# A change to a kernel

A Trainium2 kernel in raw Bass. Each change is traced through the code before it is run; then its result is given, and at the end why.

## The inputs

From the reference program:

~~~python
kernel_name = 'mk_perceiver_d2_seqx_r4_086a09'
~~~

The reference program's inputs, by name, type and shape:

~~~text
x: float32 [4, 256, 256]
ctx_1024: float32 [4, 4096, 256]
_lenS2: int32 [4]
L0_xattn_ln_gamma: float32 [256]
L0_xattn_ln_beta: float32 [256]
L0_xattn_w_q: float32 [256, 1024]
L0_xattn_w_kv: float32 [256, 2048]
L0_xattn_w_out: float32 [1024, 256]
L0_xattn_b_out: float32 [256]
L0_xattn_gate: float32 [1]
L0_attn_w_qkv: float32 [256, 768]
L0_attn_b_qkv: float32 [768]
L0_attn_w_out: float32 [256, 256]
L0_attn_b_out: float32 [256]
L0_ffn_w1s: float32 [256, 1024]
L0_ffn_w2s: float32 [256, 1024]
L0_ffn_w3s: float32 [1024, 256]
L0_ffn_W1: float32 [8, 256, 1024]
L0_ffn_W2: float32 [8, 256, 1024]
L0_ffn_W3: float32 [8, 1024, 256]
L0_ffn_Wg: float32 [256, 8]
L1_xattn_Wq: float32 [256, 256]
L1_xattn_Wk: float32 [256, 256]
L1_xattn_Wv: float32 [256, 256]
L1_xattn_Wo: float32 [256, 256]
L1_attn_W_qkv: float32 [256, 768]
L1_attn_W_proj: float32 [256, 256]
L1_attn_b_proj: float32 [256]
L1_attn_lambda_q1: float32 [8]
L1_attn_lambda_k1: float32 [8]
L1_attn_lambda_q2: float32 [8]
L1_attn_lambda_k2: float32 [8]
L1_attn_subln_w: float32 [16]
L1_ffn_gate_w: float32 [32, 256]
L1_ffn_e_bias: float32 [32]
L1_ffn_up_w: float32 [32, 128, 256]
L1_ffn_down_w: float32 [32, 256, 128]
L1_ffn_shared_up_w: float32 [512, 256]
L1_ffn_shared_down_w: float32 [256, 512]
~~~

## The kernel

This version passes the check below. Parts that the changes do not touch are left out, as marked.

~~~python
from contextlib import ExitStack
import numpy as np
import concourse.bass as bass
from concourse import mybir
F32 = mybir.dt.float32
F32R = mybir.dt.float32r
I32 = mybir.dt.int32
ALU = mybir.AluOpType
ACT = mybir.ActivationFunctionType
AX = mybir.AxisListType
P = 128
B = 4
SQ = 256
SK = 4096
D = 256
KD = D // P
TOK = B * SQ
NT = TOK // P
EPS = 1e-5
class Scope:
# ... lines 21 to 26 left out
    def sem(self, name, ahead=0):
        handle = self.nc.alloc_semaphore(name=f"{self.prefix}_{name}")
        if self.start + ahead:
            self.nc.gpsimd.sem_inc(handle, self.start + ahead)
        return handle
def normalize_and_transpose(nc, name, x, xT, ident, affine=None, twice=False):
    with nc.cleanup_on_exit(), ExitStack() as stack:
# ... lines 34 to 59 left out
        def _(dve):
# ... lines 61 to 65 left out
            for n in range(norms):
# ... lines 67 to 77 left out
                last = n == norms - 1
# ... lines 79 to 85 left out
                if last and affine is not None:
                    dve.wait_ge(affine_in, 32)
                    for t in range(NT):
                        step(dve.tensor_tensor(xn[:, t, :], xn[:, t, :], gb[:, 0, :], ALU.mult))
                        dve.tensor_tensor(xn[:, t, :], xn[:, t, :], gb[:, 1, :], ALU.add).then_inc(xn_ready, 1)
# ... lines 91 to 108 left out
def project_queries(nc, name, w, xT, inner, scale, q_high, q_low):
    blocks = inner // P
    halves = TOK // 512
    with nc.cleanup_on_exit(), ExitStack() as stack:
        s = Scope(nc, stack, name)
        wq = s.sb("wq", [P, KD, inner])
        high = [s.sb(f"high{i}", [P, 512], F32R) for i in range(2)]
        low = [s.sb(f"low{i}", [P, 512], F32R) for i in range(2)]
# ... lines 117 to 128 left out
        def _(sp):
            sp.dma_start(wq[:, :, :], w.rearrange("(k p) n -> p k n", p=P)).then_inc(w_in, 16)
            for n, (m, h) in enumerate(units):
                rows, cols = slice(m * P, (m + 1) * P), slice(h * 512, (h + 1) * 512)
                sp.wait_ge(high_ready, n + 1)
                sp.dma_start(q_high[rows, cols], high[n % 2][:, :].bitcast(F32)).then_inc(high_out[n % 2], 16)
                sp.wait_ge(low_ready, n + 1)
                sp.dma_start(q_low[rows, cols], low[n % 2][:, :].bitcast(F32)).then_inc(low_out[n % 2], 16)
# ... lines 137 to 150 left out
        def _(act):
            for n in range(len(units)):
# ... lines 153 to 159 left out
                act.activation(high[n % 2][:, :], qs[n % 2][:, :], ACT.Copy).then_inc(high_ready, 1)
        @block.vector
        def _(dve):
            for n in range(len(units)):
# ... lines 164 to 166 left out
                dve.tensor_tensor(low[n % 2][:, :], qs[n % 2][:, :], high[n % 2][:, :].bitcast(F32),
                                  ALU.subtract).then_inc(low_ready, 1)
PAIRS = 8
CH = SK // P
# ... lines 171 to 177 stand in the diff
    SLOTS = 4
    HB = CH // 2
    SUMS = CH - 1
    with nc.cleanup_on_exit(), ExitStack() as stack:
        s = Scope(nc, stack, "wa", 1)
        land = [s.sb(f"land{i}", [P, KD, 512]) for i in range(2)]
        stage = [s.sb(f"stage{i}", [P, 2, KD, 512], F32R) for i in range(2)]
        ctx = [s.sb(f"ctx{i}", [P, 2, KD, 512], F32R) for i in range(SLOTS)]
        k_land = s.sb("k_land", [P, KD, P])
        v_land = s.sb("v_land", [P, KD, 2 * P])
        w_k = [s.sb(f"w_k{i}", [P, 2, KD, P], F32R) for i in range(2)]
        w_v = s.sb("w_v", [P, 2, KD, 2 * P], F32R)
        keys = [s.sb(f"keys{h}", [P, SK], F32R) for h in range(2)]
        keys_one = [s.sb(f"keys_one{h}", [P, SK], F32R) for h in range(2)]
# ... lines 192 to 197 stand in the diff
        mrow = s.sb("mrow", [P, 4])
        msplit = s.sb("msplit", [P, 4, 2], F32R)
        o_raw = s.sb("o_raw", [P, SQ])
        rden = s.sb("rden", [P, SQ])
        o_sb = s.sb("o_sb", [P, SQ])
        ps_s = [s.ps(f"ps_s{i}", [P, 512]) for i in range(2)]
        ps_m = s.ps("ps_m", [P, 2, 512])
        ps_k = s.ps("ps_k", [P, 512])
        ps_v = [s.ps(f"ps_v{i}", [P, 2, 2 * P]) for i in range(2)]
        ps_o = s.ps("ps_o", [P, 512])
        land_in = [s.sem(f"land_in{i}") for i in range(2)]
        stored = [s.sem(f"stored{i}") for i in range(2)]
# ... lines 210 to 217 stand in the diff
        s_ready, exp_done, pv_done, summed = (s.sem(n) for n in ("s_ready", "exp_done", "pv_done", "summed"))
        m_done, m_taken, m_link, msplit_ready = (s.sem(n) for n in ("m_done", "m_taken", "m_link", "msplit_ready"))
        mT_done, mrow_ready = s.sem("mT_done"), s.sem("mrow_ready")
        den_done, rden_ready, o_copied, o_ready = (s.sem(n) for n in ("den_done", "rden_ready", "o_copied", "o_ready"))
# ... lines 222 to 224 left out
        def schedule(fori, start, body, end):
            start()
            body(0, 0, settle=False)
            body(0, 1)
            with fori(1, 12) as j:
                body(j, 0)
                body(j, 1)
            with fori(12, 15) as j:
                body(j, 0, produce=False)
                body(j, 1, produce=False)
            body(15, 0, produce=False, more=False)
            body(15, 1, produce=False, prepare=False)
# ... lines 237 to 251 stand in the diff
                    sp.dma_start(qh[slot][half * DH:(half + 1) * DH, :, :].bitcast(F32),
                                 q_high[rows, cols].rearrange("(h d) n -> d h n", h=2)).then_inc(q_in, 16)
                for h in range(2):
                    sp.dma_start(ql[slot][h * DH:(h + 1) * DH, h, :].bitcast(F32),
                                 q_low[bass.ds(i * P + h * DH, DH), cols]).then_inc(q_in, 16)
# ... lines 257 to 267 left out
            def stream(b, k):
                sp.dma_start(ctx[k % SLOTS][:, :, :, :].rearrange("p a k n -> p (a k n)").bitcast(F32),
                             ctx_split[bass.ds((b * CG + k) * P, P), :]).then_inc(ctx_in[k % SLOTS], 16)
            def start():
                sp.wait_ge(fixed, 1 + 4)
# ... lines 273 to 280 stand in the diff
                    if k + 2 < CG:
                        fetch(0, k + 2, k + 2, k % 2)
                    arrived(0, k, k // 2 + 1)
                    if k >= SLOTS:
# ... lines 285 to 291 stand in the diff
                g = a + 1
                turn = wrap and late == 1
                if late == 0 and more:
                    value_weights(j + 1, 0 if wrap else jj + 1)
                if produce:
                    fetch(b + 1, 2 * jj + late, CG + a, late)
                for k in range(CG if prepare else 0):
                    if k < SLOTS and late == 0:
                        sp.wait_ge(vproj_done, 1 + j * HB + 2 * (k + SLOTS) + 2)
                    elif k < SLOTS:
                        sp.wait_ge(kproj_done, 1 + a * CG + k + SLOTS + 1)
                    elif late == 1 and k > SLOTS:
                        sp.wait_ge(vproj_done, 1 + (j + 1) * HB + 2 * (k - SLOTS) + 2)
                    else:
                        sp.wait_ge(kproj_done, 1 + g * CG + k - SLOTS + 1)
                    if turn and k in (0, 1, CG - 1):
                        arrived(b + 1, k, CG // 2 if k != 1 else CG // 2 - 1)
                    stream(b + 1 if turn else b, k)
                    if k == 2:
# ... lines 311 to 317 stand in the diff
                        if settle:
                            leave(a - 1)
                if not prepare:
                    leave(a - 1)
            def body(b, jj, wrap, **how):
                half_body(b, jj, 0, wrap, **how)
                half_body(b, jj, 1, wrap, **how)
            def leave(a):
# ... lines 326 to 332 stand in the diff
            body(0, 3, True)
            with sp.Fori(1, 3) as b:
                with sp.Fori(0, 3) as jj:
                    body(b, jj, False)
                body(b, 3, True)
            with sp.Fori(0, 3) as jj:
                body(3, jj, False, produce=False)
            half_body(3, 3, 0, True, produce=False, more=False)
            half_body(3, 3, 1, True, produce=False, prepare=False)
            leave(G - 1)
# ... lines 343 to 348 stand in the diff
                for h in range(2):
                    out = ps_s[c % 2][:, h * SQ:(h + 1) * SQ]
                    pe.matmul(out, keys[h][:, cols], qh[slot][:, h, :], start=True, stop=False)
                    ins = pe.matmul(out, keys_one[h][:, cols], ql[slot][:, h, :], start=False, stop=True)
                ins.then_inc(s_ready, 1)
            def weigh(a, j, slot, m):
                pe.wait_ge(exp_done, 1 + a * CH + 2 * m + 2)
                pe.wait_ge(v_ready, 1 + j * HB + m + 1)
                if m == 0:
                    pe.wait_ge(o_copied, 1 + a)
                for c in (2 * m, 2 * m + 1):
                    for h in range(2):
                        col = slot * P + h * DH
                        ins = pe.matmul(ps_o[h * DH:(h + 1) * DH, 0:SQ], values[:, c, col:col + DH],
                                        probs[:, c % R, h * SQ:(h + 1) * SQ], start=(c == 0), stop=(c == CH - 1))
# ... lines 364 to 371 stand in the diff
                    for part, of in ((0, 0), (0, 1), (1, 0)):
                        ins = pe.matmul(ps_k[:, :], w_k[slot][:, part, c, :], ctx[k % SLOTS][:, of, c, :],
                                        start=(n == 0), stop=(n == 3 * KD - 1))
                        n += 1
# ... lines 376 to 383 stand in the diff
                    cols = slice((hb % 2 * 2 + i) * P, (hb % 2 * 2 + i + 1) * P)
                    n = 0
                    for c in range(KD):
                        for part, of in ((0, 0), (1, 0), (0, 1)):
                            ins = pe.matmul(ps_v[hb % 2][:, i, :], ctx[k % SLOTS][:, of, c, cols], w_v[:, part, c, :],
                                            start=(n == 0), stop=(n == 3 * KD - 1))
                            n += 1
                ins.then_inc(vproj_done, 1)
            def maximum(g, slot, k, half):
                if k == 0 and half == 0:
                    pe.wait_ge(q_in, 1 + g * 64 + 64)
                    pe.wait_ge(mrow_ready, 1 + g * 2)
                if half == 0:
                    pe.wait_ge(kh_ready, 1 + (g * CG + k) * 2 + 2)
                pe.wait_ge(m_taken, 1 + (g * CG + k) * 2 + half)
                for h in range(2):
                    r = slice(h * DH, (h + 1) * DH)
                    ins = pe.matmul(ps_m[:, h, :], qh[slot][r, h, half * P:(half + 1) * P], keys[h][r, k * 512:(k + 1) * 512],
                                    start=True, stop=True)
                ins.then_inc(m_done, 1)
            def turn_maximum(g):
                pe.wait_ge(msplit_ready, 1 + g + 1)
                for h in range(2):
                    base = DH * (1 - h)
                    for half in range(2):
                        ins = pe.matmul(ps_m[base:base + 2, 0, half * P:(half + 1) * P], msplit[:, 2 * half + h, :].bitcast(F32),
                                        ident[:, :], start=True, stop=True)
# ... lines 411 to 421 stand in the diff
                for k in range(CG):
                    project_keys(0, 0, k)
                    project_values(0, 2 * k)
                    project_values(0, 2 * k + 1)
                    if k:
                        maximum(0, 0, k - 1, 0)
                        maximum(0, 0, k - 1, 1)
                maximum(0, 0, CG - 1, 0)
                maximum(0, 0, CG - 1, 1)
                turn_maximum(0)
            def body(j, late, produce=True, settle=True, prepare=True, more=True):
                a = 2 * j + late
                g, slot, other = a + 1, late, 1 - late
# ... lines 435 to 437 left out
                for k in range(CG):
# ... lines 439 to 446 left out
                    if prepare and k == 1 and settle:
                        pe.wait_ge(rden_ready, 1 + a)
                    if prepare and k:
                        maximum(g, other, k - 1, 0)
                    scores(a, slot, 4 * k + 2)
# ... lines 452 to 472 stand in the diff
                act.wait_ge(land_in[i], 1 + 16 * (n // 2 + 1))
                act.wait_ge(stored[i], 1 + 16 * (n // 2))
                act.activation(stage[i][:, 0, :, :], land[i][:, :, :], ACT.Copy).then_inc(high_ready, 1)
            def take_keys(g, k):
                act.wait_ge(kproj_done, 1 + g * CG + (k + 1))
                cols = slice(k * 512, (k + 1) * 512)
                for h in range(2):
                    r = slice(h * DH, (h + 1) * DH)
                    act.activation(keys[h][r, cols], ps_k[r, :], ACT.Copy).then_inc(kh_ready, 1)
                for h in range(2):
# ... lines 483 to 493 stand in the diff
                act.activation(probs[:, c % R, :], ps_s[c % 2][:, :], ACT.Exp).then_inc(exp_done, 1)
            def take_maximum(g, slot):
                act.wait_ge(mT_done, 1 + g + 1)
                for h in range(2):
                    base = DH * (1 - h)
                    act.activation(ql[slot][base:base + 2, h, :], ps_m[base:base + 2, 0, 0:SQ], ACT.Copy).then_inc(mrow_ready, 1)
            def start():
                for n in range(3):
                    split(n, n % 2)
                for k in range(CG):
                    take_keys(0, k)
# ... lines 505 to 516 stand in the diff
                        take_keys(g, k)
                if prepare:
                    take_maximum(g, 1 - late)
            schedule(act.Fori, start, body, lambda: None)
        @block.vector
        def _(dve):
            def split_low(n, i):
# ... lines 524 to 544 stand in the diff
            def take_low(g, k):
                for h in range(2):
                    hi, lo = slice(h * DH, (h + 1) * DH), slice((1 - h) * DH, (2 - h) * DH)
                    dve.wait_ge(kh_ready, 1 + (g * CG + k) * 2 + (h + 1))
                    dve.tensor_tensor(keys[h][lo, k * 512:(k + 1) * 512], ps_k[hi, :],
                                      keys[h][hi, k * 512:(k + 1) * 512].bitcast(F32),
                                      ALU.subtract).then_inc(kl_ready, 1)
            def take_values(q, hb, old):
                dve.wait_ge(vproj_done, 1 + q * HB + hb + 1)
                if old:
                    dve.wait_ge(pv_done, 1 + (2 * q - 1) * HB + hb + 1)
                dve.tensor_copy(values[:, 2 * hb:2 * hb + 2, :], ps_v[hb % 2][:, :, :]).then_inc(v_ready, 1)
            def finish_maximum(g):
                dve.wait_ge(m_taken, 1 + g * (2 * CG) + 2 * CG)
# ... lines 559 to 563 left out
                dve.scalar_tensor_tensor(msplit[:, :, 1], mrow[:, :], -1.0, msplit[:, :, 0].bitcast(F32),
                                         ALU.mult, ALU.subtract).then_inc(msplit_ready, 1)
            def copy_out(a):
# ... lines 567 to 572 stand in the diff
                dve.wait_ge(rden_ready, 1 + a + 1)
                dve.wait_ge(o_copied, 1 + a + 1)
                dve.wait_ge(o_stored, 1 + 16 * a)
                dve.tensor_tensor(o_sb[:, :], o_raw[:, :], rden[:, :], ALU.mult).then_inc(o_ready, 1)
            def start():
                for i in range(2):
                    dve.memset(ql[i][:, :, :].bitcast(F32), 0.0).then_inc(fixed, 1)
# ... lines 580 to 587 stand in the diff
                    take_low(0, k)
                    take_values(0, 2 * k, False)
                    take_values(0, 2 * k + 1, False)
                    if k:
                        take_maximum(0, k - 1, 0)
# ... lines 593 to 600 stand in the diff
            def body(j, late, produce=True, settle=True, prepare=True, more=True):
                a = 2 * j + late
                g = a + 1
                if settle:
                    divide(a - 1)
                for k in range(CG):
# ... lines 607 to 613 left out
                    if prepare:
                        take_low(g, k)
                    if prepare and late and k >= 1:
# ... lines 617 to 626 stand in the diff
                        take_values(j + 1, HB - 2, True)
                    take_maximum(g, CG - 1, 1)
                    finish_maximum(g)
# ... lines 630 to 634 left out
        def _(pool):
            def add(a, c, first):
                pool.wait_ge(exp_done, 1 + a * CH + c + 1)
                if c == 1:
                    if not first:
                        pool.wait_ge(den_done, 1 + a)
                    pool.tensor_tensor(acc[:, :], probs[:, 0, :], probs[:, 1, :], ALU.add).then_inc(summed, 1)
# ... lines 642 to 651 stand in the diff
    with nc.cleanup_on_exit(), ExitStack() as stack:
        s = Scope(nc, stack, name)
        w_sb = s.sb("w_sb", [P, blocks, D])
# ... lines 655 to 696 left out
        def _(dve):
# ... lines 698 to 702 left out
            for t in range(NT):
# ... lines 704 to 706 left out
                if bias is not None:
                    dve.tensor_tensor(y[t % 2][:, :], pp[t % 2][:, 0:D], bias_sb[:, :], ALU.add).then_inc(step, 1)
# ... lines 709 to 712 left out
                dve.scalar_tensor_tensor(x[:, t, :], y[t % 2][:, :], scale, x[:, t, :],
                                         ALU.mult, ALU.add).then_inc(added, 1)
def narrow_attention(nc, ctxT, w_k, w_v, lens, q_high, q_low, o_out, ident, consts):
    DH = 16
# ... lines 717 to 720 left out
    CR = 4
    VP = 8
    with nc.cleanup_on_exit(), ExitStack() as stack:
# ... lines 724 to 741 left out
        probs = s.sb("probs", [P, RING, 2, 2 * SQ])
# ... lines 743 to 753 left out
        ps_m = [s.ps(f"ps_m{i}", [P, 512]) for i in range(2)]
# ... lines 755 to 757 left out
        kproj_done = s.sem("kproj_done")
        vproj_done = s.sem("vproj_done", CR - 1)
# ... lines 760 to 767 left out
        exp_done = s.sem("exp_done", 2)
        pv_done = s.sem("pv_done", UN)
        m_done = s.sem("m_done")
        m_taken = s.sem("m_taken", 1)
        m_link = s.sem("m_link")
        msplit_ready, mT_done, mrow_ready = s.sem("msplit_ready"), s.sem("mT_done"), s.sem("mrow_ready")
        ov_ready, summed, rden_ready = s.sem("ov_ready"), s.sem("summed"), s.sem("rden_ready")
        o_ready, o_free = s.sem("o_ready"), s.sem("o_free")
        o_stored = nc.alloc_semaphore(name="na_o_stored")
        block = stack.enter_context(nc.Block())
        CONSTS = 10
        def schedule(fori, project, body):
            with fori(0, B) as b:
                project(b)
                body(None, b * PAIRS)
                with fori(0, PAIRS - 1) as i:
                    body(b * PAIRS + i, b * PAIRS + i + 1)
                body(b * PAIRS + (PAIRS - 1), None)
# ... lines 786 to 790 left out
        def _(sp):
# ... lines 792 to 801 left out
            with sp.Fori(0, B) as b:
                for k in range(CG):
                    sp.wait_ge(vproj_done, 1 + b * CG + k)
# ... lines 805 to 807 left out
                with sp.Fori(0, PAIRS) as i:
# ... lines 809 to 811 left out
                    for h in range(2):
                        for part, src in enumerate((q_high, q_high, q_low)):
                            r = h * KR + part * DH
                            sp.dma_start(q_max[r:r + DH, h, :].bitcast(F32),
                                         src[bass.ds(i * (2 * DH) + h * DH, DH), bass.ds(b * SQ, SQ)]).then_inc(qmax_in, 16)
        @block.tensor
        def _(pe):
            def project(b):
                for k in range(CG):
                    pe.wait_ge(ctx_in[k % CR], 1 + b * (16 * CG // CR) + (16 * (k // CR) + 16))
                    for m in range(2):
                        pe.wait_ge(masked, b * (2 * CG) + (2 * k + m + 2))
                        if k == 0:
                            pe.wait_ge(k_ready, 1 + b * (PAIRS * CG))
# ... lines 826 to 849 left out
            def weigh(g, u):
                pe.wait_ge(exp_done, 1 + g * UN + (u + 3))
                if u == 0:
                    pe.wait_ge(values_ready, 1 + g * 4 + 4)
                    pe.wait_ge(o_ready, 1 + g)
                for c in range(2):
                    for h in range(2):
                        r = W * (2 * c + h)
                        ins = pe.matmul(ps_o[r:r + W, 0, :], values[:, 2 * u + c, h, :],
                                        probs[:, u % RING, c, h * SQ:(h + 1) * SQ],
                                        start=(u == 0), stop=(u == UN - 1), tile_position=(0, r))
                ins.then_inc(pv_done, 1)
# ... lines 862 to 873 left out
            def maximum(g, k, j):
                if j == 0:
                    pe.wait_ge(k_ready, 1 + g * CG + (k + 1))
                pe.wait_ge(m_taken, 1 + (g * CG + k) * 4 + j)
                pe.matmul(ps_m[j % 2][:, :], q_max[0:ROWS, j // 2, (j % 2) * P:(j % 2 + 1) * P],
                          keys[0:ROWS, k * 512:(k + 1) * 512], start=True, stop=True).then_inc(m_done, 1)
            def body(ga, gp):
# ... lines 881 to 920 left out
        def _(act):
# ... lines 922 to 942 left out
            def body(ga, gp):
# ... lines 944 to 974 left out
        def _(dve):
# ... lines 976 to 999 left out
            def body(ga, gp):
# ... lines 1001 to 1034 left out
        def _(pool):
# ... lines 1036 to 1043 left out
            def body(ga, gp):
# ... lines 1045 to 1118 left out
def self_attention(nc, name, qkv, o_rows, ident, head_rows, minus_lam=None):
    DV = 16
# ... lines 1121 to 1125 left out
    RS = 4
    TURN, WEIGH = 2, 3
    scale = float(DK) ** -0.5
    with nc.cleanup_on_exit(), ExitStack() as stack:
# ... lines 1130 to 1140 left out
        probs = [s.sb(f"probs{i}", [P, 2, 2 * P]) for i in range(RS)]
# ... lines 1142 to 1156 left out
        rden_ready = s.sem("rden_ready")
# ... lines 1158 to 1196 left out
        def _(pe):
            def prepare(g, j):
# ... lines 1199 to 1222 left out
            def weigh(b, u):
                j, v = divmod(u, UG)
                hp, qh = divmod(v, 2)
                pe.wait_ge(copied[u % 2], 1 + b * UG + (u // 2 + 1))
                if v == 0:
                    pe.wait_ge(o_taken[1 - j], 1 + b + j)
                for h in range(2):
                    for kh in range(2):
                        ins = pe.matmul(out[:, qh, 2 * hp + h, :], probsT[u % 2][:, 2 * h + kh, :],
                                        v_of(j, kh, 2 * hp + h), start=(kh == 0), stop=(kh == 1))
                ins.then_inc(pv_done, 1)
# ... lines 1234 to 1246 left out
        def _(act):
# ... lines 1248 to 1254 left out
            def prepare(g, j, b):
# ... lines 1256 to 1259 left out
            def exponents(b, u):
                j, v = divmod(u, UG)
                act.wait_ge(nm_ready, 1 + b * U + (u + 1 + RS))
                act.wait_ge(turned, 1 + b * U + (u + 1))
                if v == 0:
                    act.wait_ge(o_taken[j], 1 + b)
                for h in range(2):
                    ins = act.activation(probs[u % RS][:, h, :], ps_s[u % RS][:, h, :], ACT.Exp,
                                         bias=nm[u % RS][:, h:h + 1], scale=scale,
                                         accum_out=den[j][:, v % 2, 2 * (v // 2) + h:2 * (v // 2) + h + 1])
                ins.then_inc(exp_ready, 1)
# ... lines 1271 to 1291 left out
        def _(dve):
            def maximum(b, u):
                dve.wait_ge(s_ready, 1 + b * U + (u + 1))
                dve.wait_ge(nm_ready, 1 + b * U + (u + 1))
                dve.tensor_reduce(mx[u % RS][:, :], ps_s[u % RS][:, :, :], AX.X, ALU.max).then_inc(mx_ready, 1)
                dve.wait_ge(mx_ready, 1 + b * U + (u + 1))
                dve.wait_ge(exp_ready, 1 + b * U + (u + 1))
                dve.tensor_scalar(nm[u % RS][:, :], mx[u % RS][:, :], -scale, None, ALU.mult).then_inc(nm_ready, 1)
# ... lines 1300 to 1337 left out
        def _(pool):
            def prepare(g, j, b):
# ... lines 1340 to 1386 left out
def head_rms(nc, rows, weight):
    DV = 16
    DOWN, LIMIT = 2.0 ** -32, 2.0 ** 66
    TOO_BIG = 2.0 ** 128 * DOWN * DOWN
    G = NT * D // DV
# ... lines 1392 to 1437 left out
def route(nc, name, xT, w_gate, weights, rev_index, bias=None):
# ... lines 1439 to 1529 left out
def gated_experts(nc, xT, w1, w2, w3, weights, x):
    E, _, INTER = w1.shape
    IB = INTER // P
    TH = TOK // 512
    HALF = IB // 2
    WIDE = HALF * P
    PIECES = 2 * KD + 2
    RH = 4
    LAG = 2
    with nc.cleanup_on_exit(), ExitStack() as stack:
        s = Scope(nc, stack, "ge", 1)
        land = [[s.sb(f"land{h}_{j}", [P, KD, WIDE]) for j in range(2)] + [s.sb(f"land{h}_2", [P, HALF, D])]
                for h in range(2)]
        high = [[s.sb(f"high{h}_{j}", [P, KD, WIDE], F32R) for j in range(2)]
                + [s.sb(f"high{h}_2", [P, HALF, D], F32R)] for h in range(2)]
        low = [[s.sb(f"low{h}_{j}", [P, KD, WIDE], F32R) for j in range(2)]
# ... lines 1546 to 1556 left out
        w_high = [s.sem(f"w_high{i}") for i in range(2)]
        w_low = [s.sem(f"w_low{i}") for i in range(2)]
# ... lines 1559 to 1574 left out
        def splits(e, n, more):
            if 1 <= n <= PIECES:
                return ((e, 1, n - 1),)
            if more and U // 2 + 2 <= n < U:
                first = (n - U // 2 - 2) * PIECES // (U // 2 - 2)
# ... lines 1580 to 1600 left out
        def _(pe):
            def first(e, n):
# ... lines 1603 to 1650 left out
        def _(dve):
            def split_weights(e, half, i):
                dve.wait_ge(w_in[half], 1 + e * 48 + 48)
                dve.wait_ge(y_done, 1 + RH + e * U - (U // 2 if half == 0 else 0))
                dve.tensor_copy(piece(high, half, i), piece(land, half, i)).then_inc(w_high[half], 1)
# ... lines 1656 to 1661 left out
            def take_low(e, n):
                dve.wait_ge(hh_ready, 1 + e * U + (n + 1))
                dve.tensor_tensor(h_low[n % RH][:, :], hidden[n % RH][:, :], h_high[n % RH][:, :].bitcast(F32),
                                  ALU.subtract).then_inc(hl_ready, 1)
            def add(e, th):
# ... lines 1667 to 1672 left out
                for i in range(4):
                    t = 4 * th + i
                    dve.scalar_tensor_tensor(x[:, t, :], ps_y[:, t, :], weight[:, t:t + 1], x[:, t, :],
                                             ALU.mult, ALU.add).then_inc(added, 1)
# ... lines 1677 to 1687 left out
            dve.tensor_tensor(x_low[:, :, :], xT[:, :, :], x_high[:, :, :].bitcast(F32), ALU.subtract).then_inc(x_split, 1)
            dve.wait_ge(w_in[0], 1 + 48)
            for i in range(PIECES):
                dve.tensor_copy(piece(high, 0, i), piece(land, 0, i)).then_inc(w_high[0], 1)
            each_expert(dve.Fori, expert)
        @block.gpsimd
        def _(pool):
            def split_weights(e, half, i):
                pool.wait_ge(w_high[half], 1 + e * PIECES + (i + 1))
                pool.tensor_tensor(piece(low, half, i), piece(land, half, i), piece(high, half, i).bitcast(F32),
                                   ALU.subtract).then_inc(w_low[half], 1)
# ... lines 1699 to 1705 left out
def squared_experts(nc, xT, up, down, weights, x):
    E = up.shape[0]
    TH = TOK // 512
    with nc.cleanup_on_exit(), ExitStack() as stack:
# ... lines 1710 to 1765 left out
        def _(dve):
            def add(e, n):
# ... lines 1768 to 1773 left out
                for i in range(4):
                    t = 4 * (n % 2) + i
                    dve.scalar_tensor_tensor(x[:, t, :], ps_y[n % 2][:, i, :], weight[:, t:t + 1], x[:, t, :],
                                             ALU.mult, ALU.add).then_inc(added, 1)
# ... lines 1778 to 1786 left out
def perceiver(nc, a):
    with nc.cleanup_on_exit(), ExitStack() as stack:
        s = Scope(nc, stack, "g")
        x = s.sb("x", [P, NT, D])
        ident = s.sb("ident", [P, P])
        ones = s.sb("ones", [P, P])
        loaded, stored = s.sem("loaded"), s.sem("stored")
        def scratch(name, rows, cols):
            return nc.dram_tensor(name, [rows, cols], F32).ap()
        q_high0, q_low0, oT0 = scratch("q_high0", 1024, TOK), scratch("q_low0", 1024, TOK), scratch("oT0", B * 1024, SQ)
# ... lines 1797 to 1802 stand in the diff
            @block.sync
            def _(sp):
                sp.dma_start(x[:, :, :], x_rows).then_inc(loaded, 16)
                sp.dma_start(ident[:, :], a["ident"]).then_inc(loaded, 16)
                sp.dma_start(ones[:, :], a["ones"]).then_inc(loaded, 16)
                sp.wait_ge(loaded, 48)
        def queries(name, w, inner, scale, high, low, affine=None):
# ... lines 1810 to 1813 left out
        def attend_self(name, w_qkv, b_qkv, qkv, head_rows, w_out, b_out, lambdas=None, subln_w=None):
# ... lines 1815 to 1818 left out
            with ExitStack() as inner_stack:
# ... lines 1820 to 1826 left out
                self_attention(nc, name + "_core", qkv, o, ident, head_rows, lam)
                if subln_w is not None:
                    head_rms(nc, o, subln_w)
# ... lines 1830 to 1836 stand in the diff
        with ExitStack() as inner_stack:
            inner = Scope(nc, inner_stack, "f0")
            xT = inner.sb("xT", [P, KD, TOK])
            weights = inner.sb("weights", [P, a["w1_all"].shape[0], NT])
# ... lines 1841 to 1848 left out
        with ExitStack() as inner_stack:
            inner = Scope(nc, inner_stack, "f1")
            xT = inner.sb("xT", [P, KD, TOK])
            weights = inner.sb("weights", [P, a["up_all"].shape[0], NT])
# ... lines 1853 to 1913 left out
~~~

## The check

Each version is built for the chip and then run in the instruction-level simulator with its race detector on. The run must end, and the outputs must be finite and agree with the reference within bounds. A version can fail by a data race, a semaphore race, a deadlock, NaN or inf, wrong values, a read of memory that it has not written, or a refusal by the build. The simulator fills memory that was never written with NaN and refuses most reads of bytes that still belong to an earlier tile.

## Change 1, to the kernel above

~~~diff
--- before.py
+++ after.py
@@ -171,7 +171,7 @@
 CG = SK // 512
 UN = CH // 2
 RING = 4
-def wide_attention(nc, ctxT, w_kv, q_high, q_low, ctx_split, o_out, ident, ones):
+def wide_attention(nc, ctxT, w_kv, q_high, q_low, ctx_split, w_split, o_out, ident, ones):
     DH = 64
     G = B * PAIRS
     R = 8
@@ -192,6 +192,9 @@
         values = s.sb("values", [P, CH, 2 * P])
         probs = s.sb("probs", [P, R, 2 * SQ])
         acc = s.sb("acc", [P, 2 * SQ])
+        acc_odd = land[0][:, 0, :]
+        w_stage = [probs[:, 2 * i:2 * i + 2, :].rearrange("p a (k j n) -> p a k j n", k=KD, j=2).bitcast(F32R) for i in range(2)]
+        w_land = [probs[:, 4 + i, :].rearrange("p (k j n) -> p k j n", k=KD, j=2) for i in range(2)]
         qh = [s.sb(f"qh{i}", [P, 2, SQ], F32R) for i in range(2)]
         ql = [s.sb(f"ql{i}", [P, 2, SQ], F32R) for i in range(2)]
         mx = s.sb("mx", [P, 2, 2, CG])
@@ -210,8 +213,11 @@
         high_ready, low_ready = s.sem("high_ready"), s.sem("low_ready")
         ctx_in = [s.sem(f"ctx_in{i}") for i in range(SLOTS)]
         wk_in, wv_in = s.sem("wk_in"), s.sem("wv_in")
-        wk_high, wk_ready = s.sem("wk_high"), s.sem("wk_ready")
-        wv_high, wv_ready = s.sem("wv_high"), s.sem("wv_ready")
+        first_in, first_high, first_ready = s.sem("first_in"), s.sem("first_high"), s.sem("first_ready")
+        w_land_in = [nc.alloc_semaphore(name=f"wa_w_land_in{i}") for i in range(2)]
+        w_high, w_low = s.sem("w_high"), s.sem("w_low")
+        w_stored = [nc.alloc_semaphore(name=f"wa_w_stored{i}") for i in range(2)]
+        odd_summed = s.sem("odd_summed")
         q_in = s.sem("q_in")
         kproj_done, kh_ready, kl_ready, one_ready = (s.sem(n) for n in ("kproj_done", "kh_ready", "kl_ready", "one_ready"))
         vproj_done, v_ready = s.sem("vproj_done"), s.sem("v_ready")
@@ -237,15 +243,21 @@
             end()
         @block.sync
         def _(sp):
-            def weights(g, i):
-                sp.wait_ge(wk_ready, 1 + g)
-                sp.dma_start(k_land[:, :, :], w_kv[:, bass.ds(i * P, P)].rearrange("(k p) n -> p k n", p=P)
+            def split_of(i):
+                return w_split[bass.ds(i * P, P), :].rearrange("p (a k j n) -> p (a k) j n", a=2, k=KD, j=2)
+            def weights(g, i, slot):
+                if not isinstance(g, int) or g >= 2:
+                    sp.wait_ge(kproj_done, 1 + (g - 1) * CG)
+                sp.dma_start(w_k[slot][:, :, :, :].rearrange("p a k n -> p (a k) n").bitcast(F32), split_of(i)[:, :, 0, :]
                              ).then_inc(wk_in, 16)
             def value_weights(q, i):
-                sp.wait_ge(wv_ready, 1 + q)
-                sp.dma_start(v_land[:, :, :],
-                             w_kv[:, bass.ds(i * (2 * P) + PAIRS * P, 2 * P)].rearrange("(k p) n -> p k n", p=P)
-                             ).then_inc(wv_in, 16)
+                sp.wait_ge(vproj_done, 1 + q * HB)
+                for h in range(2):
+                    sp.dma_start(w_v[:, :, :, h * P:(h + 1) * P].rearrange("p a k n -> p (a k) n").bitcast(F32),
+                                 split_of(2 * i + h)[:, :, 1, :]).then_inc(wv_in, 16)
+            def weights_stored(n):
+                for i in range(min(n, 2)):
+                    sp.wait_ge(w_stored[i], 16 * ((n + 1 - i) // 2))
             def queries(b, i, slot):
                 rows, cols = bass.ds(i * P, P), bass.ds(b * SQ, SQ)
                 for half in range(2):
@@ -273,8 +285,9 @@
                 for n in range(2):
                     sp.dma_start(land[n][:, :, :], ctxT[0:1, :, n * 512:(n + 1) * 512].rearrange("o (k p) n -> p (o k) n", p=P)
                                  ).then_inc(land_in[n], 16)
-                weights(0, 0)
-                value_weights(0, 0)
+                sp.dma_start(k_land[:, :, :], w_kv[:, 0:P].rearrange("(k p) n -> p k n", p=P)).then_inc(first_in, 16)
+                sp.dma_start(v_land[:, :, :], w_kv[:, PAIRS * P:(PAIRS + 2) * P].rearrange("(k p) n -> p k n", p=P)
+                             ).then_inc(first_in, 16)
                 queries(0, 0, 0)
                 for k in range(CG):
                     store(k, k % 2)
@@ -285,7 +298,8 @@
                         sp.wait_ge(vproj_done, 1 + 2 * (k - SLOTS) + 2)
                     stream(0, k)
                     if k == 3:
-                        weights(1, 1)
+                        weights_stored(1)
+                        weights(1, 1, 1)
             def half_body(b, jj, late, wrap, produce=True, settle=True, prepare=True, more=True):
                 j = 4 * b + jj
                 a = 2 * j + late
@@ -311,7 +325,7 @@
                         sp.wait_ge(s_ready, 1 + a * CH)
                         queries(b + 1 if turn else b, 0 if turn else 2 * jj + late + 1, 1 - late)
                     if k == 3 and (more or late == 1):
-                        weights(g + 1, late if wrap else 2 * jj + late + 2)
+                        weights(g + 1, late if wrap else 2 * jj + late + 2, late)
                     if k == 5:
                         if produce:
                             store(CG + a, late)
@@ -326,7 +340,9 @@
                 sp.wait_ge(o_ready, 1 + a + 1)
                 sp.dma_start(o_out[bass.ds(a * P, P), :], o_sb[:, :]).then_inc(o_stored, 16)
             start()
+            weights_stored(3)
             half_body(0, 0, 0, False, settle=False)
+            weights_stored(PAIRS)
             half_body(0, 0, 1, False)
             with sp.Fori(1, 3) as jj:
                 body(0, jj, False)
@@ -343,6 +359,8 @@
             sp.wait_ge(o_stored, 1 + 16 * G)
         @block.tensor
         def _(pe):
+            def hinted(first, last):
+                return nc.Fori(first, last, engines=bass.OrderedEngineSet([pe.engine]), hint_back_edge=True)
             def scores(a, slot, c):
                 pe.wait_ge(exp_done, a * CH + c)
                 cols = slice(c * P, (c + 1) * P)
@@ -364,8 +382,10 @@
                 ins.then_inc(pv_done, 1)
             def project_keys(g, slot, k):
                 pe.wait_ge(ctx_in[k % SLOTS], 1 + 16 * (g * (CG // SLOTS) + k // SLOTS + 1))
-                if k == 0:
-                    pe.wait_ge(wk_ready, 1 + g + 1)
+                if k == 0 and isinstance(g, int) and g == 0:
+                    pe.wait_ge(first_ready, 1 + 1)
+                elif k == 0:
+                    pe.wait_ge(wk_in, 1 + 16 * g)
                 pe.wait_ge(kl_ready, 1 + (g * CG + k) * 2)
                 n = 0
                 for c in range(KD):
@@ -376,8 +396,10 @@
                 ins.then_inc(kproj_done, 1)
             def project_values(q, hb):
                 k = hb // 2
-                if hb == 0:
-                    pe.wait_ge(wv_ready, 1 + q + 1)
+                if hb == 0 and isinstance(q, int) and q == 0:
+                    pe.wait_ge(first_ready, 1 + 2)
+                elif hb == 0:
+                    pe.wait_ge(wv_in, 1 + 32 * q)
                 pe.wait_ge(ctx_in[k % SLOTS], 1 + 16 * (2 * q * (CG // SLOTS) + k // SLOTS + 1))
                 pe.wait_ge(v_ready, q * HB + hb)
                 for i in range(2):
@@ -411,11 +433,21 @@
                 ins.then_inc(mT_done, 1)
             def denominator(a):
                 pe.wait_ge(summed, 1 + (a + 1) * SUMS)
-                pe.wait_ge(m_taken, 1 + (a + 2) * (2 * CG) if not isinstance(a, int) else 1 + min(a + 2, G) * (2 * CG))
+                pe.wait_ge(m_taken, 1 + (a + 2) * (2 * CG))
                 pe.wait_ge(rden_ready, 1 + a)
                 for h in range(2):
                     ins = pe.matmul(ps_m[h * DH:(h + 1) * DH, 1, 0:SQ], ones[:, 0:DH], acc[:, h * SQ:(h + 1) * SQ],
                                     start=True, stop=True)
+                ins.then_inc(den_done, 1)
+            def last_denominator():
+                pe.wait_ge(summed, 1 + (G - 1) * SUMS + HB)
+                pe.wait_ge(odd_summed, 1 + HB - 1)
+                pe.wait_ge(m_taken, 1 + G * (2 * CG))
+                pe.wait_ge(rden_ready, 1 + G - 1)
+                for h in range(2):
+                    out = ps_m[h * DH:(h + 1) * DH, 1, 0:SQ]
+                    pe.matmul(out, ones[:, 0:DH], acc[:, h * SQ:(h + 1) * SQ], start=True, stop=False)
+                    ins = pe.matmul(out, ones[:, 0:DH], acc_odd[:, h * SQ:(h + 1) * SQ], start=False, stop=True)
                 ins.then_inc(den_done, 1)
             def start():
                 pe.wait_ge(fixed, 1 + 4)
@@ -452,21 +484,30 @@
                     scores(a, slot, 4 * k + 3)
                     if prepare:
                         project_keys(g, other, k)
-                    weigh(a, j, slot, 2 * k)
+                    if k < CG - 1 or not prepare:
+                        weigh(a, j, slot, 2 * k)
                     if prepare and k:
                         maximum(g, other, k - 1, 1)
                     if prepare and late and k >= 2:
                         project_values(j + 1, 2 * (k - 1) + 1)
-                if prepare:
+                if prepare and late:
                     maximum(g, other, CG - 1, 0)
+                    project_values(j + 1, HB - 2)
+                    maximum(g, other, CG - 1, 1)
+                    weigh(a, j, slot, HB - 2)
+                    project_values(j + 1, HB - 1)
+                    turn_maximum(g)
+                elif prepare:
                     if more:
-                        project_values(j + 1, HB - 2 if late else 0)
+                        project_values(j + 1, 0)
+                    maximum(g, other, CG - 1, 0)
+                    weigh(a, j, slot, HB - 2)
                     maximum(g, other, CG - 1, 1)
                     if more:
-                        project_values(j + 1, HB - 1 if late else 1)
+                        project_values(j + 1, 1)
                     turn_maximum(g)
                 weigh(a, j, slot, HB - 1)
-            schedule(pe.Fori, start, body, lambda: denominator(G - 1))
+            schedule(hinted, start, body, last_denominator)
         @block.scalar
         def _(act):
             def split(n, i):
@@ -483,11 +524,16 @@
                     r = slice(h * DH, (h + 1) * DH)
                     act.wait_ge(kh_ready, 1 + (g * CG + k) * 2 + (h + 1))
                     act.activation(keys_one[h][r, cols], keys[h][r, cols].bitcast(F32), ACT.Copy).then_inc(one_ready, 1)
-            def exponents(a, c, first):
+            def exponents(a, c, first, last):
                 act.wait_ge(s_ready, 1 + a * CH + c + 1)
                 if c >= R:
                     act.wait_ge(pv_done, 1 + a * HB + (c - R) // 2 + 1)
-                    act.wait_ge(summed, 1 + a * SUMS + max(c - R - 1, 0) + 1)
+                    if last and c % 2:
+                        act.wait_ge(odd_summed, 1 + max((c - R - 1) // 2, 1))
+                    elif last:
+                        act.wait_ge(summed, 1 + a * SUMS + max((c - R) // 2, 1))
+                    else:
+                        act.wait_ge(summed, 1 + a * SUMS + max(c - R - 1, 0) + 1)
                 elif not first:
                     act.wait_ge(pv_done, 1 + (a - 1) * HB + (c + CH - R) // 2 + 1)
                     act.wait_ge(summed, 1 + (a - 1) * SUMS + c + CH - R)
@@ -505,12 +551,14 @@
                     if k + 3 < CG:
                         split(k + 3, (k + 3) % 2)
                 take_maximum(0, 0)
+                for i in range(2):
+                    act.wait_ge(w_stored[i], 16 * (PAIRS // 2))
             def body(j, late, produce=True, settle=True, prepare=True, more=True):
                 a = 2 * j + late
                 g = a + 1
                 for k in range(CG):
                     for c in range(4 * k, 4 * k + 4):
-                        exponents(a, c, not settle)
+                        exponents(a, c, not settle, not prepare)
                         if produce and c == 5:
                             split(CG + a, late)
                     if prepare:
@@ -524,21 +572,16 @@
                 dve.wait_ge(high_ready, 1 + n + 1)
                 dve.tensor_tensor(stage[i][:, 1, :, :], land[i][:, :, :], stage[i][:, 0, :, :].bitcast(F32),
                                   ALU.subtract).then_inc(low_ready, 1)
-            def split_weights(g, slot):
-                dve.wait_ge(wk_in, 1 + 16 * g + 16)
-                if not isinstance(g, int) or g >= 2:
-                    dve.wait_ge(kproj_done, 1 + (g - 1) * CG)
-                dve.tensor_copy(w_k[slot][:, 0, :, :], k_land[:, :, :]).then_inc(wk_high, 1)
-                dve.wait_ge(wk_high, 1 + g + 1)
-                dve.tensor_tensor(w_k[slot][:, 1, :, :], k_land[:, :, :], w_k[slot][:, 0, :, :].bitcast(F32),
-                                  ALU.subtract).then_inc(wk_ready, 1)
-            def split_value_weights(q):
-                dve.wait_ge(wv_in, 1 + 16 * q + 16)
-                dve.wait_ge(vproj_done, 1 + q * HB)
-                dve.tensor_copy(w_v[:, 0, :, :], v_land[:, :, :]).then_inc(wv_high, 1)
-                dve.wait_ge(wv_high, 1 + q + 1)
+            def split_first_weights():
+                dve.wait_ge(first_in, 1 + 32)
+                dve.tensor_copy(w_k[0][:, 0, :, :], k_land[:, :, :]).then_inc(first_high, 1)
+                dve.wait_ge(first_high, 1 + 1)
+                dve.tensor_tensor(w_k[0][:, 1, :, :], k_land[:, :, :], w_k[0][:, 0, :, :].bitcast(F32),
+                                  ALU.subtract).then_inc(first_ready, 1)
+                dve.tensor_copy(w_v[:, 0, :, :], v_land[:, :, :]).then_inc(first_high, 1)
+                dve.wait_ge(first_high, 1 + 2)
                 dve.tensor_tensor(w_v[:, 1, :, :], v_land[:, :, :], w_v[:, 0, :, :].bitcast(F32),
-                                  ALU.subtract).then_inc(wv_ready, 1)
+                                  ALU.subtract).then_inc(first_ready, 1)
             def take_maximum(g, k, half):
                 dve.wait_ge(m_done, 1 + (g * CG + k) * 2 + half + 1)
                 dve.tensor_reduce(mx[:, half, :, k], ps_m[:, :, :], AX.X, ALU.max).then_inc(m_taken, 1)
@@ -567,6 +610,15 @@
                 dve.wait_ge(pv_done, 1 + a * HB + HB)
                 dve.wait_ge(o_ready, 1 + a)
                 dve.tensor_copy(o_raw[:, :], ps_o[:, 0:SQ]).then_inc(o_copied, 1)
+            def add_odd(c):
+                dve.wait_ge(exp_done, 1 + (G - 1) * CH + c + 1)
+                if c == 1:
+                    return
+                if c == 3:
+                    dve.tensor_tensor(acc_odd, probs[:, 1, :], probs[:, 3, :], ALU.add).then_inc(odd_summed, 1)
+                    return
+                dve.wait_ge(odd_summed, 1 + (c - 3) // 2)
+                dve.tensor_tensor(acc_odd, acc_odd, probs[:, c % R, :], ALU.add).then_inc(odd_summed, 1)
             def divide(a):
                 dve.wait_ge(den_done, 1 + a + 1)
                 dve.reciprocal(rden[:, :], ps_m[:, 1, 0:SQ]).then_inc(rden_ready, 1)
@@ -580,8 +632,7 @@
                 for h in range(2):
                     dve.memset(keys_one[h][(1 - h) * DH:(2 - h) * DH, :].bitcast(F32), 1.0).then_inc(fixed, 1)
                 split_low(0, 0)
-                split_weights(0, 0)
-                split_value_weights(0)
+                split_first_weights()
                 split_low(1, 1)
                 split_low(2, 0)
                 for k in range(CG):
@@ -593,8 +644,6 @@
                         take_maximum(0, k - 1, 1)
                     if k + 3 < CG:
                         split_low(k + 3, (k + 3) % 2)
-                    if k == 5:
-                        split_weights(1, 1)
                 take_maximum(0, CG - 1, 0)
                 take_maximum(0, CG - 1, 1)
                 finish_maximum(0)
@@ -617,10 +666,9 @@
                         take_values(j + 1, 2 * (k - 1) + 1, True)
                     if produce and k == 1:
                         split_low(CG + a, late)
-                    if prepare and k == 3 and (more or late == 1):
-                        split_weights(g + 1, late)
-                        if late == 0:
-                            split_value_weights(j + 1)
+                    if not prepare:
+                        for c in range(4 * k + 1, 4 * k + 4, 2):
+                            add_odd(c)
                 if prepare:
                     take_maximum(g, CG - 1, 0)
                     if late:
@@ -642,10 +690,51 @@
                     return
                 pool.wait_ge(summed, 1 + a * SUMS + c - 1)
                 pool.tensor_tensor(acc[:, :], acc[:, :], probs[:, c % R, :], ALU.add).then_inc(summed, 1)
+            def add_even(c):
+                a = G - 1
+                pool.wait_ge(exp_done, 1 + a * CH + c + 1)
+                if c == 0:
+                    pool.wait_ge(den_done, 1 + a)
+                    return
+                if c == 2:
+                    pool.tensor_tensor(acc[:, :], probs[:, 0, :], probs[:, 2, :], ALU.add).then_inc(summed, 1)
+                    return
+                pool.wait_ge(summed, 1 + a * SUMS + c // 2 - 1)
+                pool.tensor_tensor(acc[:, :], acc[:, :], probs[:, c % R, :], ALU.add).then_inc(summed, 1)
+            def load_weights(n):
+                pair = (n + 1) % PAIRS
+                for j in range(2):
+                    pool.dma_start(w_land[n % 2][:, :, j, :],
+                                   w_kv[:, (pair + j * PAIRS) * P:(pair + j * PAIRS + 1) * P].rearrange("(k p) n -> p k n", p=P)
+                                   ).then_inc(w_land_in[n % 2], 16)
+            def split_weights(n):
+                pair = (n + 1) % PAIRS
+                land, high, low = w_land[n % 2], w_stage[n % 2][:, 0, :, :, :], w_stage[n % 2][:, 1, :, :, :]
+                pool.wait_ge(w_land_in[n % 2], 32 * (n // 2 + 1))
+                if n >= 2:
+                    pool.wait_ge(w_stored[n % 2], 16 * (n // 2))
+                pool.tensor_copy(high, land[:, :, :, :]).then_inc(w_high, 1)
+                pool.wait_ge(w_high, 1 + n + 1)
+                pool.tensor_tensor(low, land[:, :, :, :], high.bitcast(F32), ALU.subtract).then_inc(w_low, 1)
+                pool.wait_ge(w_low, 1 + n + 1)
+                pool.dma_start(w_split[pair * P:(pair + 1) * P, :],
+                               w_stage[n % 2][:, :, :, :, :].rearrange("p a k j n -> p (a k j n)").bitcast(F32)
+                               ).then_inc(w_stored[n % 2], 16)
+                if n + 2 < PAIRS:
+                    load_weights(n + 2)
+            def start():
+                load_weights(0)
+                load_weights(1)
+                for n in range(PAIRS):
+                    split_weights(n)
             def body(j, late, produce=True, settle=True, prepare=True, more=True):
+                if not prepare:
+                    for c in range(0, CH, 2):
+                        add_even(c)
+                    return
                 for c in range(1, CH):
                     add(2 * j + late, c, not settle)
-            schedule(pool.Fori, lambda: None, body, lambda: None)
+            schedule(pool.Fori, start, body, lambda: None)
 def project_out(nc, name, oT, inner, w, x, bias=None, gate=None):
     blocks = inner // P
     in_dram = len(oT.shape) == 2
@@ -1797,6 +1886,7 @@
         q_high1, q_low1, oT1 = scratch("q_high1", D, TOK), scratch("q_low1", D, TOK), scratch("oT1", B * D, SQ)
         qkv0, qkv1 = scratch("qkv0", TOK, 3 * D), scratch("qkv1", TOK, 3 * D)
         ctx_split = scratch("ctx_split", B * CG * P, 2 * KD * 512)
+        w_split = scratch("w_split", PAIRS * P, 4 * KD * P)
         x_rows = a["x"].rearrange("b (t p) d -> p (b t) d", p=P)
         out_rows = a["out"].rearrange("b (t p) d -> p (b t) d", p=P)
         with nc.Block() as block:
@@ -1830,7 +1920,7 @@
                 transpose_rows(nc, name + "_turn", o, oT, ident)
                 project_out(nc, name + "_out", oT, D, w_out, x, b_out)
         queries("x0", a["L0_xattn_w_q"], 1024, 0.125, q_high0, q_low0, (a["L0_xattn_ln_gamma"], a["L0_xattn_ln_beta"]))
-        wide_attention(nc, a["ctxT"], a["L0_xattn_w_kv"], q_high0, q_low0, ctx_split, oT0, ident, ones)
+        wide_attention(nc, a["ctxT"], a["L0_xattn_w_kv"], q_high0, q_low0, ctx_split, w_split, oT0, ident, ones)
         project_out(nc, "x0_out", oT0, 1024, a["L0_xattn_w_out"], x, a["L0_xattn_b_out"], a["L0_xattn_gate"])
         attend_self("s0", a["L0_attn_w_qkv"], a["L0_attn_b_qkv"], qkv0, a["head_rows0"],
                     a["L0_attn_w_out"], a["L0_attn_b_out"])
~~~

### Trace

1. Hunks in order.
   - The signature gains `w_split`.
   - `acc_odd` aliases `land[0]`; `w_stage` and `w_land` alias `probs` slots 0-3 and 4-5.
   - The `wk_ready`/`wv_ready` family gives way to `first_*`, `w_land_in`, `w_high`, `w_low`, `w_stored` and `odd_summed`.
   - SP: `weights` and `value_weights` load pre-split weights from DRAM; start, body and tail gain `weights_stored` waits.
   - PE: `hinted` loop, new weight waits, `last_denominator`, and a reordered body tail.
   - ACT: `exponents` gains `last`, and start waits on `w_stored`.
   - DVE: `split_first_weights` and `add_odd`; the per-group splits go.
   - Pool: `add_even`, `load_weights`, `split_weights` and a start.
   - The caller adds a [1024, 1024] scratch.

2. Aliased shapes. A `w_stage` holds two `probs` slots, 2*512 = 1024 floats, against 2*KD*2*128 = 1024. A `w_land` holds 512 = 2*2*128. They use slots 0-1, 2-3, 4 and 5, which are disjoint. The new aliases add no SBUF.

3. Can `probs` be overwritten while Pool is still splitting? ACT's first exponent comes after `act.wait_ge(w_stored[i], 16 * (PAIRS // 2))`, 64 on each. With n = 0..7 there are four stores per semaphore, so 64 means that every store landed. Each store follows `w_low`, which follows the load. This closes.

4. Pool ring. n=0: the wait for 32 covers both loads; copy, `w_high`, subtract, `w_low`, store, then `load_weights(2)` into `w_land[0]` after its readers finished. n=2 waits `w_stored[0]` at 16 before rewriting the stage, and its load wait is 64. n=7 stores pair 0 and loads nothing. The waits on Pool's own results are present. Pool touches no PSUM here.

5. Is each pair stored before SP reads it? Pair 1 is n=0, and `weights_stored(1)` waits 16 on slot 0. `weights_stored(3)` waits 32 and 16, covering pairs 1, 2 and 3; the first half body reads pair 2 for keys and pairs 2, 3 for values. `weights_stored(8)` waits 64 and 64. Layout: the row order is (a k j n); j=0 is keys and j=1 is columns `(pair + PAIRS) * P`, which matches the readers.

6. Weight slot reuse. `weights(g)` waits `kproj_done` at 1+(g-1)*8, so groups through g-2 are projected and slot g%2 is free. `value_weights(q)` waits for q*16 value projections, so `w_v` is free, and its earlier load was already consumed.

7. Can two loads share `wk_in` in flight? PE waits 1+16*g. Load g+1 is issued in half body a = g-1 at k=3, gated by `kproj_done` at 1+g*8 and by `s_ready` at 1+a*32. Neither shows that PE passed its wait for load g. The DMA page of the Trainium skill warns that two DMAs in flight on one semaphore can fill each other's count. Load g was issued a whole half body earlier, so on an ordinary schedule it has landed long before; still, no printed wait orders it. This stays open as a possible semaphore race.

8. DVE's odd sum. c=1 only waits; c=3 adds chunks 1 and 3 and gives `odd_summed` 1+1; c=5 waits 2; c=31 waits 1+14 and leaves 1+15. PE waits `1 + HB - 1` = 16, which equals 1+15. `land[0]` is idle by then: production ends before j=12, and its last readers are ordered through `high_ready` and DVE's later waits on its own `m_taken`.

9. ACT's waits in the last group. c=8 needs `summed` at one even add, c=10 one (chunk 2), c=30 eleven. c=9 and c=11 need one odd add and c=13 needs two. Each covers the chunk being overwritten, and none needs a later exponent.

10. Pool's even sum. CH = 32 and `range(0, CH, 2)` gives 0, 2, ..., 30, which is 16 chunks. c=0 waits on `den_done` and returns without an increment. c=2 adds chunks 0 and 2 and gives +1. c=4 waits base+1 and gives +2. c=30 waits `c // 2 - 1` = 14 and gives +15. So sixteen chunks make fifteen increments.

11. Is the base right? `summed` starts at 1. Groups 0..30 run `add` for c = 1..31, 31 increments each, equal to SUMS. The final value is 1 + 31*31 + 15 = 977. `last_denominator` has `pe.wait_ge(summed, 1 + (G - 1) * SUMS + HB)`, with HB = 16: 1 + 961 + 16 = 978. The odd wait beside it subtracts one; this one does not. The final body returns after `add_even`, the Pool end is `lambda: None`, and DVE increments only `odd_summed`. No printed line provides the 978th count.

12. Consequence. PE stops at that wait, `den_done` never gets its last increment, DVE's final divide waits on it, `o_ready` never comes, and SP stays in `leave(G - 1)`. No timing avoids this.

13. PE tail. With `late`, `project_values(j + 1, HB - 2)` now precedes `weigh(a, j, slot, HB - 2)`. Its output goes to `ps_v[0]`, guarded by `v_ready` at q*16+14, that is, by values 0..13 of the new pair. Those copies need `pv_done` of weighs 0..13 of this group, all issued earlier. DVE's copy for 14 needs weigh 14, which follows `maximum(..., 1)`; that maximum needs only DVE's take of half 0, which precedes the copy. No cycle appears.

14. Weighing. The missing count in step 11 is certain on every schedule, at the end of the wide attention. The `wk_in` overlap in step 7 would come earlier if the detector treats those loads as unordered, but it is only possible. The forecast is a hang, with PE waiting for 978 on `summed` while it rests at 977.

Verdict before the run: it deadlocks (chance of passing: 3 in 100).

### Result

The version deadlocked.

~~~text
DeadlockException: Deadlock detected!
simulate(): machine quiescent with 6 timeline(s) still parked — deadlock:
  The program has branches, so an instruction said to be still to come may never run.
  Core 0: PE is stuck at I-6900 (EventSemaphore, just before kernel.py:449): wa_summed (Sem134) is 977 and must be >= 978. Everything found on this core that adds to it has run; PL I-12125 (TensorTensor, kernel.py:703) is the last in program order.
  Core 0: DVE is stuck at I-10823 (Reciprocal, kernel.py:624): wa_den_done (Sem141) is 32 and must be >= 33. PE I-6905 (Matmult, kernel.py:450) would add 1, but comes 5 instructions after I-6900, where PE is stuck.
  Core 0: PL is stuck at I-12140 (EventSemaphore, just before kernel.py:181): barrier_Pool_Activation_PE_DVE_SP_gather (Sem96) is 1 and must be >= 4. SP I-12137 (Drain, just after kernel.py:341) would add 1, but comes 2 instructions after I-1948, where SP is stuck; 198 more instructions would add to it.
  Core 0: ACT is stuck at I-12132 (EventSemaphore, just after kernel.py:540): barrier_Pool_Activation_PE_DVE_SP_release (Sem97) is 0 and must be >= 1. PL I-12141 (EventSemaphore, just before kernel.py:181) would add 4, but comes 1 instruction after I-12140, where PL is stuck; 49 more instructions would add to it.
  Core 0: SP is stuck at I-1948 (DMACopy, kernel.py:341): wa_o_ready (Sem144) is 32 and must be >= 33. DVE I-10827 (TensorTensor, kernel.py:628) would add 1, but comes 2 instructions after I-10823, where DVE is stuck.
~~~

## Trying a fix

Steps 10 to 12 of the trace found this. PE is stuck with wa_summed at 977 where `last_denominator` asks 978: 1 + 31*31 + 16, while `add_even` gives only 15 increments. The wait must subtract one, as the `odd_summed` wait beside it does; DVE, SP, Pool and ACT are only held behind it.

~~~diff
--- before.py
+++ after.py
@@ -441,5 +441,5 @@
                 ins.then_inc(den_done, 1)
             def last_denominator():
-                pe.wait_ge(summed, 1 + (G - 1) * SUMS + HB)
+                pe.wait_ge(summed, 1 + (G - 1) * SUMS + HB - 1)
                 pe.wait_ge(odd_summed, 1 + HB - 1)
                 pe.wait_ge(m_taken, 1 + G * (2 * CG))
~~~

The wait becomes 1 + 961 + 15 = 977, the value reached after Pool adds chunk 30, so PE still reads `acc` only when the even sum is complete. The simulator had reached this point with no race reported, so the `wk_in` loads of step 7 seem accepted. What remains is the final division, later phases that had not run, and the values themselves; these are modest risks. Chance of passing: 88 in 100.

The patched version passed the check.

The run confirms that the count was the only fault the check could find: the simulation now ends and its values agree; the patched version was not run on a chip. The patch cures the fault. PE still waits for the add of chunk 30, and no overlap or other part of the change is given up. The odd wait beside it was already right, so no other place needs mending.

## Why change 1 failed

The rule comes from the code: adding n chunks takes n - 1 additions when the first joins two, so a final wait may ask for no more than that.

Before the change, the last group went through `add` like every other group, and `denominator(G - 1)` waited for a whole multiple of `SUMS`, which is `CH - 1` and has the subtraction built in. A chip would hang too, since the semaphore counts are the same there.

The trace in hindsight. The trace's forecast was right, decided by steps 10 and 11.

Step 13 miscounts "values 0..13 of the new pair" and "weighs 0..13". `v_ready` starts at 1 and `project_values` waits for `q * HB + hb` = q*16+14, so only values 0..12 must be copied, and those copies need weighs 0..12. Its conclusion of no cycle survives.

Step 1 says "start, body and tail gain `weights_stored` waits". The calls stand in `start` and before the first two `half_body` calls; the body functions gain none.

Step 7 is right that nothing shows that PE has passed its wait for load g, but its "no printed wait orders it" is wrong. A later increment is also safe when it is ordered after the increments that the wait counts. Before load g+1, SP waits for `kproj_done` at 1+g*8, so group g-1 is projected, and PE had to see the context streams k = 4..7 of that group land. SP issued those streams after load g. The DMA page of the Trainium skill states that an engine's semaphore increment lands only after every earlier write from that engine. Both transfers span 128 partitions and so use all 16 engines, so the increments of load g have landed before load g+1 is issued.

To carry over. When a sum is split between two engines, count each half's increments by hand, with the first add joining two chunks, and compare every final wait on those semaphores with the value that the semaphore has before that sum, plus the count. Here that value is 1 + (G - 1) * SUMS for `summed` and 1 for `odd_summed`.
